# A change to a kernel

A Trainium2 kernel in raw Bass. Each change is traced through the code before it is run; then its result is given, and at the end why.

## The inputs

The reference program's inputs, by name, type and shape:

~~~text
x: float32 [64, 256, 256]
adj: float32 [256, 256]
L0_gnn_W1: float32 [256, 512]
L0_gnn_W2: float32 [512, 1024]
L0_gnn_W3: float32 [1024, 256]
L1_gnn_W1: float32 [256, 128]
L1_gnn_b1: float32 [128]
L1_gnn_W2: float32 [128, 256]
L1_gnn_b2: float32 [256]
~~~

## The kernel

This version passes the check below. Parts that the changes do not touch are left out, as marked.

~~~python
from contextlib import ExitStack
import concourse.bass as bass
from concourse import mybir
F32 = mybir.dt.float32
ALU = mybir.AluOpType
ACT = mybir.ActivationFunctionType
AX = mybir.AxisListType
P = 128
N = 256
NB = N // P
LAST = N - 2
KS = 15
ROUNDS = 5
REFINE = 2
UNROLL = 15
LN_EPS = 1e-5
HOUSE = 12
TURN = 4 * UNROLL + 4
STURM = TURN * ((N - 1) // UNROLL) + 9
VTURN = 3 * UNROLL + 4
S_UNITS = 8
CONSTS = 13
STEPS = 18
FRAG = 4
LEVELS = 4
NEAR = 1e-12
DEFLATE = 0.45 * 8 * 2.0 ** -24 / 2 ** 0.5
def gnn_spectral_kernel(nc, x, adj, g_w1, g_w2, g_w3, s_w1, s_b1, s_w2, s_b2, out):
    B = x.shape[0]
    F = x.shape[2]
    H1 = g_w1.shape[1]
    H2 = g_w2.shape[1]
    HS = s_w1.shape[1]
# ... lines 34 to 36 left out
    x1_dram = nc.dram_tensor("x1_dram", (B, N, F), F32, kind="Internal").ap()
    x1rows = x1_dram.rearrange("n (b p) f -> n p b f", p=P)
    with ExitStack() as ctx:
        def sb(name, shape):
            return ctx.enter_context(nc.sbuf_tensor(name, shape, F32))
        def pb(name, shape):
            return ctx.enter_context(nc.psum_tensor(name, shape, F32))
        def sem(name):
            return ctx.enter_context(nc.semaphore(name))
        ones = sb("ones", [P, P])
        ident = sb("ident", [P, NB, N])
        below = sb("below", [P, NB, N])
        cut = sb("cut", [P, KS])
        index = sb("index", [P, NB])
        w1 = sb("w1", [P, FB, H1])
        w2 = sb("w2", [P, H1B, H2])
        w3 = sb("w3", [P, H2B, F])
# ... lines 54 to 65 left out
        A = sb("A", [P, NB, N])
        tmp = sb("tmp", [P, NB, N])
        QT = sb("QT", [P, NB, N])
        prod = sb("prod", [P, NB, N])
        small = sb("small", [P, 16, NB])
        xe = sb("xe", [P, NB, 2])
        u = sb("u", [P, NB])
        un = sb("un", [P, NB])
        pn = sb("pn", [P, NB])
# ... lines 75 to 77 left out
        Db = sb("Db", [P, N])
        ne2 = sb("ne2", [P, N])
        Eabs = sb("Eabs", [P, N])
        points = sb("points", [P, NB, KS])
        piv = sb("piv", [P, UNROLL + 1, NB * KS])
        negs = sb("negs", [P, UNROLL, NB * KS])
        nec = sb("nec", [P, UNROLL])
        pinv = sb("pinv", [P, NB * KS])
        cnt = sb("cnt", [P, NB * KS])
        below_j = sb("below_j", [P, NB, KS])
        found = sb("found", [P, NB])
        lo = sb("lo", [P, NB])
        step = sb("step", [P, 1])
        lam = sb("lam", [P, NB])
        ext = sb("ext", [P, 8])
        Y = sb("Y", [P, N, NB])
# ... lines 94 to 106 left out
        Z = sb("Z", [P, NB, N])
# ... lines 108 to 112 left out
        T = sb("T", [P, NB, N])
        R = sb("R", [P, NB, N])
        E = sb("E", [P, NB, N])
# ... lines 116 to 119 left out
        U = sb("U", [P, NB, N])
        UT = sb("UT", [P, NB, N])
# ... lines 122 to 138 left out
        ps = [pb(f"ps{i}", [P, 512]) for i in range(8)]
        p_sc, p_p, p_u, p_g = ps[0], ps[1], ps[2], ps[3]
# ... lines 141 to 146 left out
        consts, transposed, deg_ready, deg_root = sem("consts"), sem("transposed"), sem("deg_ready"), sem("deg_root")
        dis_ready, dis_rows, qt_init, setup_v = sem("dis_ready"), sem("dis_rows"), sem("qt_init"), sem("setup_v")
        col_ready, dots, root, house_v = sem("col_ready"), sem("dots"), sem("root"), sem("house_v")
        u_ready, pcol, prow, urow = sem("u_ready"), sem("pcol"), sem("prow"), sem("urow")
        pn_ready, kappa, grow, qprod, qt_done = sem("pn_ready"), sem("kappa"), sem("grow"), sem("qprod"), sem("qt_done")
        un_ready, dots_sb = sem("un_ready"), sem("dots_sb")
        diag_ready, diag_rows, tri_v, sturm_v, vec_v = sem("diag_ready"), sem("diag_rows"), sem("tri_v"), sem("sturm_v"), sem("vec_v")
        lam_ready, lam_top, z_root_in, z_root = sem("lam_ready"), sem("lam_top"), sem("z_root_in"), sem("z_root")
        z_ready, z_turned, zt_ready, u_made, u_saved, ut_saved = (
            sem("z_ready"), sem("z_turned"), sem("zt_ready"), sem("u_made"), sem("u_saved"), sem("ut_saved"))
        ln_sum, ln_mean, ln_sq, ln_p, h_ready = sem("ln_sum"), sem("ln_mean"), sem("ln_sq"), sem("ln_p"), sem("h_ready")
        gram, tz_ready, e_ready, ze_ready = sem("gram"), sem("tz_ready"), sem("e_ready"), sem("ze_ready")
        w_ready, ln2_p, s_evac = sem("w_ready"), sem("ln2_p"), sem("s_evac")
        unit, evac, x1_ready, x1_saved = sem("unit"), sem("evac"), sem("x1_ready"), sem("x1_saved")
        ln2_v, h2_ready = sem("ln2_v"), sem("h2_ready")
        s_unit, s_agg, s_hid, s_out, fin_ready, stored = (
            sem("s_unit"), sem("s_agg"), sem("s_hid"), sem("s_out"), sem("fin_ready"), sem("stored"))
        LN_AT = (3, 10)
        FROM_ONE = (qprod, house_v, sturm_v, vec_v, evac, x1_ready, s_unit, s_out, fin_ready)
        primer = sb("primer", [P, len(FROM_ONE)])
        block = ctx.enter_context(nc.Block())
        def blocks(k0):
            return range(1 if k0 + 1 >= P else 0, NB)
        WITH_STEPS = LAST // STEPS
        GROUPS = [(0, 3), (3, 6), (6, 8), (8, 11), (11, WITH_STEPS)]
        TAIL = range(STEPS * WITH_STEPS, LAST)
        PAIRS = B // 2
        UNITS = [(s, j, q) for s, parts in
                 (("agg", 1), ("hid", NB), ("agg2", H1B // 2), ("hid2", H2B // 2), ("g3", 1), ("res", 1))
                 for j in range(2) for q in range(parts)]
        NU = len(UNITS)
        AT = {n: i for i, n in enumerate(UNITS)}
        PARTS = {"agg": 1, "hid": 1, "agg2": 1, "hid2": 2, "g3": 4, "res": 1}
        FRAGS = [(i, p, PARTS[st]) for i, (st, _, _) in enumerate(UNITS) for p in range(PARTS[st])]
        ENDS = [[i] if p == n - 1 else [] for i, p, n in FRAGS]
        assert len(FRAGS) == 2 * STEPS
        @block.sync
        def _(sp):
            sp.dma_start(adj_sb[:, :, :], adj.rearrange("(b p) n -> p b n", p=P)).then_inc(load_adj, 16)
            for dst, src in ((w1, g_w1), (w2, g_w2), (w3, g_w3), (v1, s_w1)):
                sp.dma_start(dst[:, :, :], src.rearrange("(b p) n -> p b n", p=P)).then_inc(load_w, 16)
            sp.dma_start(v2[:, :], s_w2).then_inc(load_w, 16)
            sp.dma_start(c1[:, :], s_b1.rearrange("(p o) -> p o", o=1)).then_inc(load_w, 16)
            sp.dma_start(c2[:, :], s_b2.rearrange("(o n) -> o n", o=1).to_broadcast([P, F])).then_inc(load_w, 16)
            def load(dst, sems, pair):
                for j in range(2):
                    sp.dma_start(dst[:, j, :, :], xrows[bass.ds(2 * pair + j, 1), :, :, :]
                                 .rearrange("o p b f -> p (o b) f")).then_inc(sems[j], 16)
            def save_pair(pair):
                sp.wait_ge(x1_ready, 2 * pair + 3)
                for j in range(2):
                    sp.dma_start(x1rows[bass.ds(2 * pair + j, 1), :, :, :].rearrange("o p b f -> p (o b) f"),
                                 xr[:, j, :, :]).then_inc(x1_saved, 16)
                sp.wait_ge(x1_saved, 32 * pair + 32)
# ... lines 201 to 212 left out
            def load_one(b, slot):
                sp.dma_start(xin[:, slot, :, :], x1rows[bass.ds(b, 1), :, :, :]
                             .rearrange("o p b f -> p (o b) f")).then_inc(load_x1[slot], 16)
            def store_one(b, slot):
                sp.wait_ge(fin_ready, b + 2)
                sp.dma_start(outrows[bass.ds(b, 1), :, :, :].rearrange("o p b f -> p (o b) f"),
                             xin[:, slot, :, :]).then_inc(stored, 16)
                sp.wait_ge(stored, 16 * b + 16)
# ... lines 221 to 229 left out
        def _(pool):
            pool.memset(ones[:, :], 1.0).then_inc(consts, 1)
            pool.memset(below[:, :, :], 1.0).then_inc(consts, 1)
            pool.memset(ident[:, :, :], 0.0).then_inc(consts, 1)
            pool.memset(mhalf[:, :], -0.5).then_inc(consts, 1)
            pool.memset(Eb[:, :], 0.0).then_inc(consts, 1)
            for i, value in enumerate((-1.0 / F, 1.0 / F, LN_EPS, -1.0)):
                pool.memset(coef[:, i, :], value).then_inc(consts, 1)
            for i, first in enumerate(FROM_ONE):
                pool.memset(primer[:, i:i + 1], 0.0).then_inc(first, 1)
            pool.wait_ge(consts, 9)
            pool.affine_select(out=ident[:, :, :], in_=ident[:, :, :], compare_op=ALU.not_equal, fill=1.0, base=0,
                               pattern=[[P, NB], [-1, N]], channel_multiplier=1).then_inc(consts, 1)
            pool.affine_select(out=below[:, :, :], in_=below[:, :, :], compare_op=ALU.is_gt, fill=0.0, base=0,
                               pattern=[[P, NB], [-1, N]], channel_multiplier=1).then_inc(consts, 1)
            pool.iota(cut[:, :], pattern=[[1, KS]], base=1, channel_multiplier=0,
                      allow_small_or_imprecise_dtypes=True).then_inc(consts, 1)
            pool.iota(index[:, :], pattern=[[P, NB]], base=0, channel_multiplier=1,
                      allow_small_or_imprecise_dtypes=True).then_inc(consts, 1)
            pool.wait_ge(consts, CONSTS)
            pool.tensor_copy(QT[:, :, :], ident[:, :, :]).then_inc(qt_done, 1)
            def add_product(k, b0):
                pool.wait_ge(qprod, k + 2)
                pool.wait_ge(qt_done, k + 1)
                pool.tensor_tensor(QT[:, b0:NB, :], QT[:, b0:NB, :], prod[:, b0:NB, :], ALU.add).then_inc(qt_done, 1)
            def ln_minus_mean(pair, j):
                st = stat[:, j, :, :]
                n = 2 * pair + j
                pool.wait_ge(ln_sum, n + 1)
                pool.tensor_tensor(st[:, 1, :], st[:, 0, :], coef[:, 0, :], ALU.mult).then_inc(ln_mean, 1)
            def ln_scale(pair, j):
                st = stat[:, j, :, :]
                n = 2 * pair + j
                pool.wait_ge(ln_sq, n + 1)
                pool.tensor_tensor(st[:, 3, :], st[:, 2, :], coef[:, 1, :], ALU.mult).then_inc(ln_p, 1)
                pool.wait_ge(ln_p, 4 * n + 1)
                pool.tensor_tensor(st[:, 3, :], st[:, 3, :], coef[:, 2, :], ALU.add).then_inc(ln_p, 1)
                pool.wait_ge(ln_p, 4 * n + 2)
                pool.tensor_tensor(st[:, 4, :], st[:, 3, :], mhalf[:, :], ALU.pow).then_inc(ln_p, 1)
                pool.wait_ge(ln_p, 4 * n + 3)
                pool.tensor_tensor(st[:, 5, :], st[:, 1, :], st[:, 4, :], ALU.mult).then_inc(ln_p, 1)
            def add_x(pair, j):
                pool.wait_ge(load_xr[j], 16 * pair + 16)
                pool.wait_ge(evac, NU * pair + AT["res", j, 0] + 2)
                pool.tensor_tensor(xr[:, j, :, :], xr[:, j, :, :], res[:, j, :, :], ALU.add).then_inc(x1_ready, 1)
# ... lines 275 to 297 left out
            def ln2_scalars(pair, s):
                b = 2 * pair + s
                pool.wait_ge(ln2_v, 4 * NB * pair + 4 * NB)
                pool.tensor_tensor(rs[:, s, 0, :], mv[:, s, :, 1], coef[:, 2, :], ALU.add).then_inc(ln2_p, 1)
                pool.wait_ge(ln2_p, 4 * b + 1)
                pool.tensor_tensor(rs[:, s, 1, :], rs[:, s, 0, :], mhalf[:, :], ALU.pow).then_inc(ln2_p, 1)
                pool.wait_ge(ln2_p, 4 * b + 2)
                pool.tensor_tensor(rs[:, s, 2, :], mv[:, s, :, 0], rs[:, s, 1, :], ALU.mult).then_inc(ln2_p, 1)
                pool.wait_ge(ln2_p, 4 * b + 3)
                pool.tensor_tensor(rs[:, s, 3, :], rs[:, s, 2, :], coef[:, 3, :], ALU.mult).then_inc(ln2_p, 1)
# ... lines 308 to 311 left out
        def _(act):
            act.wait_ge(deg_ready, 1)
            act.activation(small[:, 3, :], small[:, 2, :], ACT.Sqrt).then_inc(deg_root, 1)
            def step_root(k):
                act.wait_ge(dots_sb, k + 1)
                act.activation(sc[:, 0:1], sc[:, 8:9], ACT.Sqrt, bias=tiny[:, 0:1]).then_inc(root, 1)
            def step_product(k, bl):
                act.wait_ge(grow, k + 1)
                act.wait_ge(un_ready, k + 1)
                act.wait_ge(qt_done, k + 1)
                for b in bl:
                    ins = act.activation(prod[:, b, :], p_g[:, 0:N], ACT.Copy, scale=un[:, b:b + 1])
                ins.then_inc(qprod, 1)
            def ln_sums(pair, j):
                act.wait_ge(load_xl[j], 16 * pair + 16)
                for b in range(NB):
                    ins = act.activation(h[:, j, b, :], xl[:, j, b, :], ACT.Copy, accum_out=stat[:, j, 0, b:b + 1])
                ins.then_inc(ln_sum, 1)
            def ln_squares(pair, j):
                act.wait_ge(ln_mean, 2 * pair + j + 1)
                for b in range(NB):
                    ins = act.activation(h[:, j, b, :], xl[:, j, b, :], ACT.Square,
                                         bias=stat[:, j, 1, b:b + 1], accum_out=stat[:, j, 2, b:b + 1])
                ins.then_inc(ln_sq, 1)
            def ln_apply(pair, j):
                act.wait_ge(ln_p, 4 * (2 * pair + j) + 4)
                for b in range(NB):
                    ins = act.activation(h[:, j, b, :], xl[:, j, b, :], ACT.Relu,
                                         bias=stat[:, j, 5, b:b + 1], scale=stat[:, j, 4, b:b + 1])
                ins.then_inc(h_ready, 1)
            LN = (ln_sums, ln_squares, ln_apply)
            def evacuate(pair, i):
                stage, j, q = UNITS[i]
                dst = {"agg": lambda: aggT[:, j, :, :], "hid": lambda: hid[:, j, q:q + 1, :],
                       "agg2": lambda: agg2T[:, j, 2 * q:2 * q + 2, :],
                       "hid2": lambda: hid2T[:, j, 2 * q:2 * q + 2, :],
                       "g3": lambda: g3[:, j, :, :], "res": lambda: res[:, j, :, :]}[stage]()
                act.wait_ge(unit, NU * pair + i + 1)
                if stage == "res":
                    act.wait_ge(x1_ready, 2 * pair + j + 1)
                act.activation(dst.rearrange("p a n -> p (a n)"), ring[i % 4][:, :],
                               ACT.Relu if stage in ("hid", "hid2") else ACT.Copy).then_inc(evac, 1)
# ... lines 354 to 373 left out
            def pair_body(pair, more):
                for i in range(NU):
                    evacuate(pair, i)
                    for j in range(2):
                        if more and AT["hid2", j, 0] <= i < AT["hid2", j, 0] + len(LN):
                            LN[i - AT["hid2", j, 0]](pair + 1, j)
# ... lines 380 to 404 left out
        def _(dve):
            count = [0]
            def link(ins):
                count[0] += 1
                ins.then_inc(setup_v, 1)
                dve.wait_ge(setup_v, count[0])
            link(dve.memset(tiny[:, :], 1e-30))
            dve.memset(xe[:, :, :], 0.0).then_inc(setup_v, 1)
            dve.memset(u[:, :], 0.0).then_inc(setup_v, 1)
            dve.memset(un[:, :], 0.0).then_inc(setup_v, 1)
            count[0] += 3
            dve.wait_ge(transposed, 1)
            dve.wait_ge(load_adj, 16)
            dve.wait_ge(consts, CONSTS)
            link(dve.tensor_copy(adjT[:, :, :].rearrange("p b n -> p (b n)"), ps[7][:, :]))
            dve.tensor_tensor(weightT[:, :, :], adjT[:, :, :], adjT[:, :, :], ALU.mult).then_inc(w_ready, 1)
# ... lines 421 to 424 left out
            link(dve.tensor_tensor(small[:, 1, :], small[:, 1, :], small[:, 0, :], ALU.subtract))
            dve.tensor_scalar(small[:, 2, :], small[:, 1, :], 1e-30, None, ALU.max).then_inc(deg_ready, 1)
            dve.wait_ge(deg_root, 1)
            link(dve.reciprocal(small[:, 4, :], small[:, 3, :]))
# ... lines 429 to 432 left out
            link(dve.tensor_scalar(small[:, 6, :], small[:, 1, :], 0.0, None, ALU.is_gt))
            dve.tensor_tensor(small[:, 7, :], small[:, 4, :], small[:, 6, :], ALU.mult).then_inc(dis_ready, 1)
            dve.wait_ge(dis_ready, 1)
            link(dve.tensor_scalar(small[:, 8, :], small[:, 7, :], -0.5, None, ALU.mult))
            link(dve.tensor_tensor(small[:, 9, :], small[:, 7, :], small[:, 1, :], ALU.mult))
            link(dve.tensor_tensor(small[:, 9, :], small[:, 9, :], small[:, 7, :], ALU.mult))
            link(dve.tensor_scalar(small[:, 9, :], small[:, 9, :], -1.0, None, ALU.add))
            dve.wait_ge(dis_rows, 1)
            for b in range(NB):
                link(dve.scalar_tensor_tensor(tmp[:, b, :], tmp[:, b, :], small[:, 8, b:b + 1], p_p[:, 0:N],
# ... lines 443 to 446 left out
            def householder(k, k0, bl):
                b0 = bl[0]
                def done(i):
                    dve.wait_ge(house_v, HOUSE * k + i + 1)
                def at(ins):
                    ins.then_inc(house_v, 1)
                dve.wait_ge(house_v, HOUSE * k + 1)
                dve.tensor_tensor(xe[:, b0:NB, 0], A[:, b0:NB, bass.ds(k, 1)].squeeze(2),
                                  below[:, b0:NB, bass.ds(k, 1)].squeeze(2), ALU.mult).then_inc(col_ready, 1)
                dve.wait_ge(dots, k + 1)
                dve.tensor_copy(sc[:, 8:10], p_sc[:, 0:2]).then_inc(dots_sb, 1)
# ... lines 458 to 466 left out
                dve.scalar_tensor_tensor(u[:, b0:NB], xe[:, b0:NB, 1], sc[:, 4:5], xe[:, b0:NB, 0],
                                         ALU.mult, ALU.subtract).then_inc(u_ready, 1)
                at(dve.tensor_scalar(sc[:, 5:6], sc[:, 9:10], sc[:, 4:5], sc[:, 4:5], ALU.subtract, ALU.mult))
                done(5)
# ... lines 471 to 473 left out
                dve.wait_ge(u_ready, k + 1)
                dve.tensor_scalar(un[:, b0:NB], u[:, b0:NB], sc[:, 6:7], None, ALU.mult).then_inc(un_ready, 1)
                at(dve.tensor_copy(xe[:, b0:NB, 1], ident[:, b0:NB, bass.ds(k + 2, 1)].squeeze(2)))
                at(dve.tensor_copy(Eb[:, bass.ds(k, 1)], sc[:, 4:5]))
                dve.wait_ge(pcol, k + 1)
                dve.tensor_scalar(pn[:, b0:NB], p_sc[:, 8 + b0:8 + NB], sc[:, 6:7], None,
                                  ALU.mult).then_inc(pn_ready, 1)
                dve.wait_ge(prow, k + 1)
                dve.wait_ge(un_ready, k + 1)
                for b in bl:
                    ins = dve.scalar_tensor_tensor(A[:, b, k0:N], p_p[:, k0:N], un[:, b:b + 1], A[:, b, k0:N],
                                                   ALU.mult, ALU.add)
                at(ins)
                dve.wait_ge(kappa, k + 1)
# ... lines 488 to 492 left out
                done(11)
                dve.wait_ge(urow, k + 1)
                for b in bl:
                    ins = dve.scalar_tensor_tensor(A[:, b, k0:N], p_u[:, k0:N], w[:, b:b + 1], A[:, b, k0:N],
# ... lines 497 to 504 left out
            dve.wait_ge(house_v, HOUSE * LAST + 1)
            dve.tensor_tensor(tmp[:, :, :], A[:, :, :], ident[:, :, :], ALU.mult).then_inc(diag_ready, 1)
            dve.wait_ge(diag_rows, 1)
            link(dve.tensor_copy(Db[:, :], p_p[:, 0:N]))
# ... lines 509 to 522 left out
            for b in range(NB):
                link(dve.tensor_copy(lo[:, b:b + 1], ext[:, 4:5]))
            link(dve.scalar_tensor_tensor(step[:, :], ext[:, 3:4], 2.0, ext[:, 2:3], ALU.mult, ALU.add))
            W = NB * KS
            with dve.Fori(0, ROUNDS) as r:
                base = r * STURM + 1
                def done(i):
                    dve.wait_ge(sturm_v, base + i)
                def at(ins):
                    ins.then_inc(sturm_v, 1)
                done(0)
                at(dve.tensor_scalar(step[:, :], step[:, :], 1.0 / (KS + 1), None, ALU.mult))
                done(1)
                at(dve.scalar_tensor_tensor(points[:, :, :], cut[:, :].unsqueeze(1).to_broadcast([P, NB, KS]),
                                            step[:, 0:1], lo[:, :].unsqueeze(2).to_broadcast([P, NB, KS]),
                                            ALU.mult, ALU.add))
                done(2)
                pts = points[:, :, :].rearrange("p a c -> p (a c)")
                at(dve.tensor_scalar(piv[:, UNROLL, :], pts, Db[:, 0:1], -1.0, ALU.subtract, ALU.mult))
                at(dve.memset(negs[:, :, :], 0.0))
                done(4)
                at(dve.tensor_scalar(negs[:, 0, :], piv[:, UNROLL, :], 0.0, None, ALU.is_lt))
                with dve.Fori(0, (N - 1) // UNROLL) as g:
                    turn = base + 5 + TURN * g
                    dve.wait_ge(sturm_v, turn)
                    dve.tensor_scalar(nec[:, :], ne2[:, bass.ds(g * UNROLL, UNROLL)], 1.0, None,
                                      ALU.mult).then_inc(sturm_v, 1)
                    dve.tensor_copy(piv[:, 0, :], piv[:, UNROLL, :]).then_inc(sturm_v, 1)
                    dve.wait_ge(sturm_v, turn + 2)
                    dve.tensor_tensor(piv[:, 1:UNROLL + 1, :],
                                      Db[:, bass.ds(g * UNROLL + 1, UNROLL)].unsqueeze(2).to_broadcast([P, UNROLL, W]),
                                      pts.unsqueeze(1).to_broadcast([P, UNROLL, W]), ALU.subtract).then_inc(sturm_v, 1)
                    for c in range(UNROLL):
                        for a in range(NB):
                            dve.wait_ge(sturm_v, turn + 3 + (2 * NB * c - NB + a + 1 if c else 0))
                            dve.reciprocal(pinv[:, a * KS:a * KS + KS],
                                           piv[:, c, a * KS:a * KS + KS]).then_inc(sturm_v, 1)
                        for a in range(NB):
                            dve.wait_ge(sturm_v, turn + 3 + 2 * NB * c + a + 1)
                            dve.scalar_tensor_tensor(piv[:, c + 1, a * KS:a * KS + KS], pinv[:, a * KS:a * KS + KS],
                                                     nec[:, c:c + 1], piv[:, c + 1, a * KS:a * KS + KS],
                                                     ALU.mult, ALU.add).then_inc(sturm_v, 1)
                    dve.wait_ge(sturm_v, turn + TURN - 1)
                    dve.scalar_tensor_tensor(negs[:, :, :], piv[:, 1:UNROLL + 1, :], 0.0, negs[:, :, :],
                                             ALU.is_lt, ALU.add).then_inc(sturm_v, 1)
                M = 5 + TURN * ((N - 1) // UNROLL) - 1
                done(M + 1)
                at(dve.tensor_reduce(cnt[:, :], negs[:, :, :].rearrange("p i c -> p c i"), AX.X, ALU.add))
                done(M + 2)
                at(dve.tensor_tensor(below_j[:, :, :], cnt[:, :].rearrange("p (a c) -> p a c", a=NB),
                                     index[:, :].unsqueeze(2).to_broadcast([P, NB, KS]), ALU.is_le))
                done(M + 3)
                at(dve.tensor_reduce(found[:, :], below_j[:, :, :], AX.X, ALU.add))
                done(M + 4)
                at(dve.scalar_tensor_tensor(lo[:, :], found[:, :], step[:, 0:1], lo[:, :], ALU.mult, ALU.add))
            dve.wait_ge(sturm_v, STURM * ROUNDS + 1)
            dve.scalar_tensor_tensor(lam[:, :], step[:, 0:1].to_broadcast([P, NB]), 0.5, lo[:, :],
                                     ALU.mult, ALU.add).then_inc(lam_ready, 1)
            dve.wait_ge(lam_ready, 1)
# ... lines 582 to 588 left out
            with dve.Fori(0, (N - 1) // UNROLL) as g:
                turn = VTURN * g + 1
                dve.wait_ge(vec_v, turn)
                dve.tensor_scalar(qc[:, :, :], Qfb[:, bass.ds(g * UNROLL, UNROLL + 1), :], 1.0, None,
                                  ALU.mult).then_inc(vec_v, 1)
                dve.tensor_scalar(nefc[:, :, :], NEfb[:, bass.ds(g * UNROLL, UNROLL), :], 1.0, None,
                                  ALU.mult).then_inc(vec_v, 1)
                for c in range(UNROLL):
                    def done(j):
                        dve.wait_ge(vec_v, turn + 2 + 3 * c + j)
                    done(0)
                    dve.reciprocal(rc[:, c, :], qc[:, c, :]).then_inc(vec_v, 1)
                    done(1)
                    dve.scalar_tensor_tensor(guard[:, :], rc[:, c, :], 1e20, nefc[:, c, :],
                                             ALU.min, ALU.mult).then_inc(vec_v, 1)
                    done(2)
                    dve.tensor_tensor(qc[:, c + 1, :], qc[:, c + 1, :], guard[:, :], ALU.add).then_inc(vec_v, 1)
                dve.wait_ge(vec_v, turn + VTURN - 2)
                dve.tensor_scalar(Qfb[:, bass.ds(g * UNROLL + 1, UNROLL), :], qc[:, 1:UNROLL + 1, :], 1.0, None,
                                  ALU.mult).then_inc(vec_v, 1)
# ... lines 609 to 628 left out
            link(dve.tensor_tensor(Zsq[:, :, :], Z[:, :, :], Z[:, :, :], ALU.mult))
            dve.tensor_reduce(nrm[:, 0, :], Zsq[:, :, :], AX.X, ALU.add).then_inc(z_root_in, 1)
            dve.wait_ge(z_root, 1)
            link(dve.reciprocal(nrm[:, 2, :], nrm[:, 1, :]))
# ... lines 633 to 635 left out
            for b in range(NB):
# ... lines 637 to 640 left out
                link(dve.tensor_tensor(T[:, b, 0:N - 1], T[:, b, 0:N - 1], tmp[:, b, 0:N - 1], ALU.add))
            dve.wait_ge(lam_top, 1)
            link(dve.tensor_copy(lamrow[:, :], ps[3][:, 0:N]))
            for b in range(NB):
# ... lines 645 to 647 left out
            link(dve.reciprocal(winv[:, :, :], tmp[:, :, :]))
            dve.tensor_copy(thr[:, 1:2], lamrow[:, N - 1:N]).then_inc(z_ready, 1)
            dve.wait_ge(z_ready, 1)
            def flat(t):
                return t[:, :, :].rearrange("p b n -> p (b n)")
            dve.wait_ge(z_turned, 1)
            dve.tensor_copy(flat(Zt), ps[0][:, :]).then_inc(zt_ready, 1)
            for n in range(REFINE):
                dve.wait_ge(gram, 2 * n + 1)
                link(dve.tensor_copy(flat(up), ps[2][:, :]))
                dve.tensor_tensor(flat(R), flat(ident), ps[1][:, :], ALU.subtract).then_inc(tz_ready, 1)
                dve.wait_ge(tz_ready, n + 1)
                for b in range(NB):
# ... lines 661 to 664 left out
                link(dve.scalar_tensor_tensor(tmp[:, :, :], R[:, :, :], 0.5 * NEAR, tmp[:, :, :], ALU.mult, ALU.add))
                dve.tensor_tensor(E[:, :, :], tmp[:, :, :], winv[:, :, :], ALU.mult).then_inc(e_ready, 1)
                dve.wait_ge(ze_ready, n + 1)
                link(dve.tensor_tensor(flat(Zt), flat(Zt), ps[1][:, :], ALU.add))
                dve.tensor_tensor(flat(Z), flat(Z), ps[2][:, :], ALU.add).then_inc(zt_ready, 1)
            dve.wait_ge(zt_ready, REFINE + 1)
            link(dve.tensor_tensor(Zsq[:, :, :], Z[:, :, :], Z[:, :, :], ALU.mult))
# ... lines 672 to 710 left out
            def statistics(j, slot, turn):
                dve.wait_ge(load_x1[slot], 16 * turn + 16)
                for r in range(NB):
                    dve.bn_stats(bn[:, j, r, :], xin[:, slot, r, :]).then_inc(ln2_v, 1)
            def aggregate(j):
                for r in range(NB):
                    dve.bn_aggr(mv[:, j, r, :], bn[:, j, r, :]).then_inc(ln2_v, 1)
            def add_bias(pair, j):
                dve.wait_ge(s_unit, S_UNITS * pair + 6 + j)
                dve.tensor_tensor(so[:, j, :, :], p2[j][2][:, :].rearrange("p (a n) -> p a n", a=NB),
                                  c2[:, :].unsqueeze(1).to_broadcast([P, NB, F]), ALU.add).then_inc(s_out, 1)
            def add_x1(pair, j, slot):
                dve.wait_ge(s_unit, S_UNITS * pair + 8 + j)
                dve.tensor_tensor(xin[:, slot, :, :], p2[j][3][:, :].rearrange("p (a n) -> p a n", a=NB),
                                  xin[:, slot, :, :], ALU.add).then_inc(fin_ready, 1)
# ... lines 726 to 749 left out
        def _(pe):
            pe.wait_ge(consts, CONSTS)
            pe.wait_ge(load_adj, 16)
            for b in range(NB):
# ... lines 754 to 756 left out
            ins.then_inc(transposed, 1)
            def spread(dst, col, rhs, bl):
                for b in bl:
                    ins = pe.matmul(dst, col(b).to_broadcast([P, P]), rhs(b), start=b == bl[0], stop=b == bl[-1])
                return ins
            pe.wait_ge(dis_ready, 1)
            spread(p_p[:, 0:N], lambda b: small[:, 7, b:b + 1], lambda b: ident[:, b, :], range(NB)).then_inc(dis_rows, 1)
            def group(dst, terms):
                return [(dst, a, b, n == 0, n == len(terms) - 1) for n, (a, b) in enumerate(terms)]
            def unit_matmuls(i):
                stage, j, q = UNITS[i]
                bank = ring[i % 4]
                half = [bank[:, 0:N], bank[:, N:2 * N]]
                if stage == "agg":
                    return sum([group(half[f], [(h[:, j, b, P * f:P * f + P], weightT[:, b, :]) for b in range(NB)])
                                for f in range(FB)], [])
                if stage == "hid":
                    return group(bank[:, :], [(aggT[:, j, f, P * q:P * q + P], w1[:, f, :]) for f in range(FB)])
                if stage == "agg2":
                    return sum([group(half[c], [(hid[:, j, b, P * (2 * q + c):P * (2 * q + c) + P], weightT[:, b, :])
                                                for b in range(NB)]) for c in range(2)], [])
                if stage == "hid2":
                    return sum([group(half[c], [(w2[:, d, P * (2 * q + c):P * (2 * q + c) + P], agg2T[:, j, d, :])
                                                for d in range(H1B)]) for c in range(2)], [])
                if stage == "g3":
                    return sum([group(half[m], [(hid2T[:, j, d, P * m:P * m + P], w3[:, d, :]) for d in range(H2B)])
                                for m in range(NB)], [])
                return sum([group(half[m], [(weightT[:, b, P * m:P * m + P], g3[:, j, b, :]) for b in range(NB)])
                            for m in range(NB)], [])
            BEFORE = {"hid": "agg", "agg2": "hid", "hid2": "agg2", "g3": "hid2", "res": "g3"}
            def fragment(pair, f):
                i, part, parts = FRAGS[f]
                stage, j, _ = UNITS[i]
                if part == 0 and stage == "agg":
                    pe.wait_ge(h_ready, 2 * pair + j + 1)
                    pe.wait_ge(evac, NU * pair + 1)
                elif part == 0:
                    need = max(n for n, (st, jj, _) in enumerate(UNITS) if st == BEFORE[stage] and jj == j)
                    pe.wait_ge(evac, NU * pair + max(need, i - 4) + 2)
                mms = unit_matmuls(i)
                n = len(mms) // parts
                for dst, a, b, start, stop in mms[n * part:n * part + n]:
                    ins = pe.matmul(dst, a, b, start=start, stop=stop)
                if part == parts - 1:
                    ins.then_inc(unit, 1)
            def step_dots(k, bl):
                pe.wait_ge(col_ready, k + 1)
                spread(p_sc[:, 0:2], lambda b: xe[:, b, 0:1], lambda b: xe[:, b, :], bl).then_inc(dots, 1)
            def step_products(k, k0, bl):
                pe.wait_ge(u_ready, k + 1)
                for m in bl:
                    for b in bl:
                        ins = pe.matmul(p_sc[:, 8 + m:9 + m], A[:, b, P * m:P * m + P], u[:, b:b + 1],
                                        start=b == bl[0], stop=b == bl[-1])
                ins.then_inc(pcol, 1)
                spread(p_p[:, k0:N], lambda b: u[:, b:b + 1], lambda b: A[:, b, k0:N], bl).then_inc(prow, 1)
                pe.wait_ge(pn_ready, k + 1)
                spread(p_sc[:, 4:5], lambda b: pn[:, b:b + 1], lambda b: u[:, b:b + 1], bl).then_inc(kappa, 1)
                spread(p_u[:, k0:N], lambda b: u[:, b:b + 1], lambda b: ident[:, b, k0:N], bl).then_inc(urow, 1)
                pe.wait_ge(qt_done, k + 1)
                spread(p_g[:, 0:N], lambda b: u[:, b:b + 1], lambda b: QT[:, b, :], bl).then_inc(grow, 1)
            pe.wait_ge(load_w, 16 * 7)
            pe.wait_ge(w_ready, 1)
# ... lines 820 to 833 left out
                pe.matmul(p_p[:, 0:N], ones[:, :], tmp[:, b, :], start=b == 0, stop=b == NB - 1)
            pe.matmul(p_sc[:, 5:6], A[:, NB - 1, N - 2:N - 1].to_broadcast([P, P]), ident[:, NB - 1, N - 1:N],
                      start=True, stop=True).then_inc(diag_rows, 1)
            with pe.Fori(WITH_STEPS, PAIRS) as t:
                for f in range(len(FRAGS)):
                    fragment(t, f)
            pe.wait_ge(lam_ready, 1)
            for b in range(NB):
                ins = pe.matmul(ps[3][:, P * b:P * b + P], lam[:, b:b + 1].to_broadcast([P, P]), ident[:, 0, 0:P],
                                start=True, stop=True)
            ins.then_inc(lam_top, 1)
            def turn_z():
                for b in range(NB):
                    for c in range(NB):
                        ins = pe.transpose(ps[0][:, N * c + P * b:N * c + P * b + P], Z[:, b, P * c:P * c + P],
                                           ident[:, 0, 0:P])
                ins.then_inc(z_turned, 1)
            def product(bank, lhs, rhs):
                for m in range(NB):
                    for b in range(NB):
                        ins = pe.matmul(bank[:, N * m:N * m + N], lhs[:, b, P * m:P * m + P], rhs[:, b, :],
                                        start=b == 0, stop=b == NB - 1)
                return ins
            pe.wait_ge(z_ready, 1)
            turn_z()
            for n in range(REFINE):
                pe.wait_ge(zt_ready, n + 1)
                product(ps[1], Zt, Zt)
                product(ps[2], T, Zt).then_inc(gram, 1)
                pe.wait_ge(tz_ready, n + 1)
                product(ps[0], Zt, up).then_inc(gram, 1)
                pe.wait_ge(e_ready, n + 1)
                product(ps[1], Z, E)
                product(ps[2], E, Z).then_inc(ze_ready, 1)
            pe.wait_ge(z_ready, 2)
            turn_z()
            pe.wait_ge(zt_ready, REFINE + 2)
            pe.wait_ge(qt_done, LAST + 1)
            product(ps[1], QT, Zt)
            product(ps[2], Zt, QT).then_inc(u_made, 1)
            pe.wait_ge(u_saved, 2)
            def run(mms):
                for dst, a, b, start, stop in mms:
                    ins = pe.matmul(dst, a, b, start=start, stop=stop)
                return ins
# ... lines 879 to 897 left out
_INS = ["x", "adj", "L0_gnn_W1", "L0_gnn_W2", "L0_gnn_W3", "L1_gnn_W1", "L1_gnn_b1", "L1_gnn_W2", "L1_gnn_b2"]
_OUTS = [((64, 256, 256), "float32")]
def kernel(**inputs):
# ... lines 901 to 906 left out
    for name in _INS:
        a = _np.ascontiguousarray(inputs[name])
        arrays[f"in_{name}_dram"] = a
        args.append(nc.dram_tensor(f"in_{name}_dram", a.shape, _mybir.dt.from_np(a.dtype), kind="ExternalInput").ap())
    for i, (shape, dtype) in enumerate(_OUTS):
        dt = _mybir.dt.from_np(_np.dtype(dtype))
        args.append(nc.dram_tensor(f"out_{i}_dram", shape, dt, kind="ExternalOutput").ap())
# ... lines 914 to 917 left out
~~~

## The check

Each version is built for the chip and then run in the instruction-level simulator with its race detector on. The run must end, and the outputs must be finite and agree with the reference within bounds. A version can fail by a data race, a semaphore race, a deadlock, NaN or inf, wrong values, a read of memory that it has not written, or a refusal by the build. The simulator fills memory that was never written with NaN and refuses most reads of bytes that still belong to an earlier tile.

## Change 1, to the kernel above

~~~diff
--- before.py
+++ after.py
@@ -9,17 +9,19 @@
 N = 256
 NB = N // P
 LAST = N - 2
-KS = 15
-ROUNDS = 5
+C0 = 16
+KS = 20
+ROUNDS = 2
 REFINE = 2
 UNROLL = 15
 LN_EPS = 1e-5
 HOUSE = 12
 TURN = 4 * UNROLL + 4
-STURM = TURN * ((N - 1) // UNROLL) + 9
+STURM0 = TURN * ((N - 1) // UNROLL) + 5
+STURM = STURM0 + 4
 VTURN = 3 * UNROLL + 4
 S_UNITS = 8
-CONSTS = 13
+CONSTS = 14
 STEPS = 18
 FRAG = 4
 LEVELS = 4
@@ -47,6 +49,10 @@
         ident = sb("ident", [P, NB, N])
         below = sb("below", [P, NB, N])
         cut = sb("cut", [P, KS])
+        cut0 = sb("cut0", [P, C0])
+        points0 = sb("points0", [P, C0])
+        cnt0 = sb("cnt0", [P, C0])
+        found0 = sb("found0", [P, NB, 4])
         index = sb("index", [P, NB])
         w1 = sb("w1", [P, FB, H1])
         w2 = sb("w2", [P, H1B, H2])
@@ -155,6 +161,7 @@
         z_ready, z_turned, zt_ready, u_made, u_saved, ut_saved = (
             sem("z_ready"), sem("z_turned"), sem("zt_ready"), sem("u_made"), sem("u_saved"), sem("ut_saved"))
         ln_sum, ln_mean, ln_sq, ln_p, h_ready = sem("ln_sum"), sem("ln_mean"), sem("ln_sq"), sem("ln_p"), sem("h_ready")
+        cnt_ready, cnt_rows = sem("cnt_ready"), sem("cnt_rows")
         gram, tz_ready, e_ready, ze_ready = sem("gram"), sem("tz_ready"), sem("e_ready"), sem("ze_ready")
         w_ready, ln2_p, s_evac = sem("w_ready"), sem("ln2_p"), sem("s_evac")
         unit, evac, x1_ready, x1_saved = sem("unit"), sem("evac"), sem("x1_ready"), sem("x1_saved")
@@ -171,6 +178,7 @@
         GROUPS = [(0, 3), (3, 6), (6, 8), (8, 11), (11, WITH_STEPS)]
         TAIL = range(STEPS * WITH_STEPS, LAST)
         PAIRS = B // 2
+        FIRST_ROUND = WITH_STEPS + 3
         UNITS = [(s, j, q) for s, parts in
                  (("agg", 1), ("hid", NB), ("agg2", H1B // 2), ("hid2", H2B // 2), ("g3", 1), ("res", 1))
                  for j in range(2) for q in range(parts)]
@@ -243,6 +251,8 @@
             pool.affine_select(out=below[:, :, :], in_=below[:, :, :], compare_op=ALU.is_gt, fill=0.0, base=0,
                                pattern=[[P, NB], [-1, N]], channel_multiplier=1).then_inc(consts, 1)
             pool.iota(cut[:, :], pattern=[[1, KS]], base=1, channel_multiplier=0,
+                      allow_small_or_imprecise_dtypes=True).then_inc(consts, 1)
+            pool.iota(cut0[:, :], pattern=[[1, C0]], base=1, channel_multiplier=C0,
                       allow_small_or_imprecise_dtypes=True).then_inc(consts, 1)
             pool.iota(index[:, :], pattern=[[P, NB]], base=0, channel_multiplier=1,
                       allow_small_or_imprecise_dtypes=True).then_inc(consts, 1)
@@ -408,6 +418,8 @@
                 count[0] += 1
                 ins.then_inc(setup_v, 1)
                 dve.wait_ge(setup_v, count[0])
+            def flat(t):
+                return t[:, :, :].rearrange("p b n -> p (b n)")
             link(dve.memset(tiny[:, :], 1e-30))
             dve.memset(xe[:, :, :], 0.0).then_inc(setup_v, 1)
             dve.memset(u[:, :], 0.0).then_inc(setup_v, 1)
@@ -481,7 +493,7 @@
                 dve.wait_ge(prow, k + 1)
                 dve.wait_ge(un_ready, k + 1)
                 for b in bl:
-                    ins = dve.scalar_tensor_tensor(A[:, b, k0:N], p_p[:, k0:N], un[:, b:b + 1], A[:, b, k0:N],
+                    ins = dve.scalar_tensor_tensor(A[:, b, k0:N], p_p[:, k0:N], u[:, b:b + 1], A[:, b, k0:N],
                                                    ALU.mult, ALU.add)
                 at(ins)
                 dve.wait_ge(kappa, k + 1)
@@ -523,59 +535,78 @@
             for b in range(NB):
                 link(dve.tensor_copy(lo[:, b:b + 1], ext[:, 4:5]))
             link(dve.scalar_tensor_tensor(step[:, :], ext[:, 3:4], 2.0, ext[:, 2:3], ALU.mult, ALU.add))
-            W = NB * KS
+            def sturm_counts(base, pts, chains, width):
+                W = chains * width
+                def at(ins):
+                    ins.then_inc(sturm_v, 1)
+                dve.wait_ge(sturm_v, base)
+                at(dve.tensor_scalar(piv[:, UNROLL, 0:W], pts, Db[:, 0:1], -1.0, ALU.subtract, ALU.mult))
+                at(dve.memset(negs[:, :, 0:W], 0.0))
+                dve.wait_ge(sturm_v, base + 2)
+                at(dve.tensor_scalar(negs[:, 0, 0:W], piv[:, UNROLL, 0:W], 0.0, None, ALU.is_lt))
+                with dve.Fori(0, (N - 1) // UNROLL) as g:
+                    turn = base + 3 + TURN * g
+                    dve.wait_ge(sturm_v, turn)
+                    at(dve.tensor_scalar(nec[:, :], ne2[:, bass.ds(g * UNROLL, UNROLL)], 1.0, None, ALU.mult))
+                    at(dve.tensor_copy(piv[:, 0, 0:W], piv[:, UNROLL, 0:W]))
+                    dve.wait_ge(sturm_v, turn + 2)
+                    at(dve.tensor_tensor(piv[:, 1:UNROLL + 1, 0:W],
+                                         Db[:, bass.ds(g * UNROLL + 1, UNROLL)].unsqueeze(2)
+                                         .to_broadcast([P, UNROLL, W]),
+                                         pts.unsqueeze(1).to_broadcast([P, UNROLL, W]), ALU.subtract))
+                    for c in range(UNROLL):
+                        for a in range(chains):
+                            lane = slice(a * width, a * width + width)
+                            dve.wait_ge(sturm_v, turn + 3 + (4 * c - chains + a + 1 if c else 0))
+                            ins = dve.reciprocal(pinv[:, lane], piv[:, c, lane])
+                            ins.then_inc(sturm_v, 2 // chains)
+                        for a in range(chains):
+                            lane = slice(a * width, a * width + width)
+                            dve.wait_ge(sturm_v, turn + 3 + 4 * c + (a + 1) * 2 // chains)
+                            ins = dve.scalar_tensor_tensor(piv[:, c + 1, lane], pinv[:, lane], nec[:, c:c + 1],
+                                                           piv[:, c + 1, lane], ALU.mult, ALU.add)
+                            ins.then_inc(sturm_v, 2 // chains)
+                    dve.wait_ge(sturm_v, turn + TURN - 1)
+                    at(dve.scalar_tensor_tensor(negs[:, :, 0:W], piv[:, 1:UNROLL + 1, 0:W], 0.0, negs[:, :, 0:W],
+                                                ALU.is_lt, ALU.add))
+                dve.wait_ge(sturm_v, base + STURM0 - 2)
+                at(dve.tensor_reduce(cnt[:, 0:W], negs[:, :, 0:W].rearrange("p i c -> p c i"), AX.X, ALU.add))
+            link(dve.tensor_scalar(step[:, :], step[:, :], 1.0 / (P * C0 + 1), None, ALU.mult))
+            dve.scalar_tensor_tensor(points0[:, :], cut0[:, :], step[:, 0:1], ext[:, 4:5].to_broadcast([P, C0]),
+                                     ALU.mult, ALU.add).then_inc(sturm_v, 1)
+            sturm_counts(2, points0[:, :], 1, C0)
+            dve.wait_ge(sturm_v, STURM0 + 1)
+            dve.tensor_copy(cnt0[:, :], cnt[:, 0:C0]).then_inc(cnt_ready, 1)
+            dve.wait_ge(cnt_rows, 1)
+            for q in range(4):
+                for a in range(NB):
+                    ins = dve.tensor_scalar(flat(tmp), ps[q][:, :], index[:, a:a + 1], None, ALU.is_le, ALU.add,
+                                            accum_out=found0[:, a, q:q + 1])
+                    link(ins)
+            link(dve.tensor_reduce(found[:, :], found0[:, :, :], AX.X, ALU.add))
+            link(dve.scalar_tensor_tensor(lo[:, :], found[:, :], step[:, 0:1], lo[:, :], ALU.mult, ALU.add))
             with dve.Fori(0, ROUNDS) as r:
-                base = r * STURM + 1
+                base = r * STURM + STURM0 + 2
                 def done(i):
                     dve.wait_ge(sturm_v, base + i)
                 def at(ins):
                     ins.then_inc(sturm_v, 1)
                 done(0)
-                at(dve.tensor_scalar(step[:, :], step[:, :], 1.0 / (KS + 1), None, ALU.mult))
+                dve.tensor_scalar(step[:, :], step[:, :], 1.0 / (KS + 1), None, ALU.mult).then_inc(sturm_v, 1)
                 done(1)
                 at(dve.scalar_tensor_tensor(points[:, :, :], cut[:, :].unsqueeze(1).to_broadcast([P, NB, KS]),
                                             step[:, 0:1], lo[:, :].unsqueeze(2).to_broadcast([P, NB, KS]),
                                             ALU.mult, ALU.add))
-                done(2)
-                pts = points[:, :, :].rearrange("p a c -> p (a c)")
-                at(dve.tensor_scalar(piv[:, UNROLL, :], pts, Db[:, 0:1], -1.0, ALU.subtract, ALU.mult))
-                at(dve.memset(negs[:, :, :], 0.0))
-                done(4)
-                at(dve.tensor_scalar(negs[:, 0, :], piv[:, UNROLL, :], 0.0, None, ALU.is_lt))
-                with dve.Fori(0, (N - 1) // UNROLL) as g:
-                    turn = base + 5 + TURN * g
-                    dve.wait_ge(sturm_v, turn)
-                    dve.tensor_scalar(nec[:, :], ne2[:, bass.ds(g * UNROLL, UNROLL)], 1.0, None,
-                                      ALU.mult).then_inc(sturm_v, 1)
-                    dve.tensor_copy(piv[:, 0, :], piv[:, UNROLL, :]).then_inc(sturm_v, 1)
-                    dve.wait_ge(sturm_v, turn + 2)
-                    dve.tensor_tensor(piv[:, 1:UNROLL + 1, :],
-                                      Db[:, bass.ds(g * UNROLL + 1, UNROLL)].unsqueeze(2).to_broadcast([P, UNROLL, W]),
-                                      pts.unsqueeze(1).to_broadcast([P, UNROLL, W]), ALU.subtract).then_inc(sturm_v, 1)
-                    for c in range(UNROLL):
-                        for a in range(NB):
-                            dve.wait_ge(sturm_v, turn + 3 + (2 * NB * c - NB + a + 1 if c else 0))
-                            dve.reciprocal(pinv[:, a * KS:a * KS + KS],
-                                           piv[:, c, a * KS:a * KS + KS]).then_inc(sturm_v, 1)
-                        for a in range(NB):
-                            dve.wait_ge(sturm_v, turn + 3 + 2 * NB * c + a + 1)
-                            dve.scalar_tensor_tensor(piv[:, c + 1, a * KS:a * KS + KS], pinv[:, a * KS:a * KS + KS],
-                                                     nec[:, c:c + 1], piv[:, c + 1, a * KS:a * KS + KS],
-                                                     ALU.mult, ALU.add).then_inc(sturm_v, 1)
-                    dve.wait_ge(sturm_v, turn + TURN - 1)
-                    dve.scalar_tensor_tensor(negs[:, :, :], piv[:, 1:UNROLL + 1, :], 0.0, negs[:, :, :],
-                                             ALU.is_lt, ALU.add).then_inc(sturm_v, 1)
-                M = 5 + TURN * ((N - 1) // UNROLL) - 1
+                sturm_counts(base + 2, points[:, :, :].rearrange("p a c -> p (a c)"), NB, KS)
+                M = STURM0 + 1
+                done(M)
+                at(dve.tensor_tensor(below_j[:, :, :], cnt[:, 0:NB * KS].rearrange("p (a c) -> p a c", a=NB),
+                                     index[:, :].unsqueeze(2).to_broadcast([P, NB, KS]), ALU.is_le))
                 done(M + 1)
-                at(dve.tensor_reduce(cnt[:, :], negs[:, :, :].rearrange("p i c -> p c i"), AX.X, ALU.add))
+                at(dve.tensor_reduce(found[:, :], below_j[:, :, :], AX.X, ALU.add))
                 done(M + 2)
-                at(dve.tensor_tensor(below_j[:, :, :], cnt[:, :].rearrange("p (a c) -> p a c", a=NB),
-                                     index[:, :].unsqueeze(2).to_broadcast([P, NB, KS]), ALU.is_le))
-                done(M + 3)
-                at(dve.tensor_reduce(found[:, :], below_j[:, :, :], AX.X, ALU.add))
-                done(M + 4)
                 at(dve.scalar_tensor_tensor(lo[:, :], found[:, :], step[:, 0:1], lo[:, :], ALU.mult, ALU.add))
-            dve.wait_ge(sturm_v, STURM * ROUNDS + 1)
+            dve.wait_ge(sturm_v, STURM * ROUNDS + STURM0 + 2)
             dve.scalar_tensor_tensor(lam[:, :], step[:, 0:1].to_broadcast([P, NB]), 0.5, lo[:, :],
                                      ALU.mult, ALU.add).then_inc(lam_ready, 1)
             dve.wait_ge(lam_ready, 1)
@@ -648,8 +679,6 @@
             link(dve.reciprocal(winv[:, :, :], tmp[:, :, :]))
             dve.tensor_copy(thr[:, 1:2], lamrow[:, N - 1:N]).then_inc(z_ready, 1)
             dve.wait_ge(z_ready, 1)
-            def flat(t):
-                return t[:, :, :].rearrange("p b n -> p (b n)")
             dve.wait_ge(z_turned, 1)
             dve.tensor_copy(flat(Zt), ps[0][:, :]).then_inc(zt_ready, 1)
             for n in range(REFINE):
@@ -759,8 +788,12 @@
                 for b in bl:
                     ins = pe.matmul(dst, col(b).to_broadcast([P, P]), rhs(b), start=b == bl[0], stop=b == bl[-1])
                 return ins
+            def row(dst, col, bl):
+                for b in bl:
+                    ins = pe.transpose(dst[:, P * b:P * b + P], col(b).to_broadcast([P, P]), ident[:, 0, 0:P])
+                return ins
             pe.wait_ge(dis_ready, 1)
-            spread(p_p[:, 0:N], lambda b: small[:, 7, b:b + 1], lambda b: ident[:, b, :], range(NB)).then_inc(dis_rows, 1)
+            row(p_p, lambda b: small[:, 7, b:b + 1], range(NB)).then_inc(dis_rows, 1)
             def group(dst, terms):
                 return [(dst, a, b, n == 0, n == len(terms) - 1) for n, (a, b) in enumerate(terms)]
             def unit_matmuls(i):
@@ -809,10 +842,10 @@
                         ins = pe.matmul(p_sc[:, 8 + m:9 + m], A[:, b, P * m:P * m + P], u[:, b:b + 1],
                                         start=b == bl[0], stop=b == bl[-1])
                 ins.then_inc(pcol, 1)
-                spread(p_p[:, k0:N], lambda b: u[:, b:b + 1], lambda b: A[:, b, k0:N], bl).then_inc(prow, 1)
                 pe.wait_ge(pn_ready, k + 1)
                 spread(p_sc[:, 4:5], lambda b: pn[:, b:b + 1], lambda b: u[:, b:b + 1], bl).then_inc(kappa, 1)
-                spread(p_u[:, k0:N], lambda b: u[:, b:b + 1], lambda b: ident[:, b, k0:N], bl).then_inc(urow, 1)
+                row(p_p, lambda b: pn[:, b:b + 1], bl).then_inc(prow, 1)
+                row(p_u, lambda b: u[:, b:b + 1], bl).then_inc(urow, 1)
                 pe.wait_ge(qt_done, k + 1)
                 spread(p_g[:, 0:N], lambda b: u[:, b:b + 1], lambda b: QT[:, b, :], bl).then_inc(grow, 1)
             pe.wait_ge(load_w, 16 * 7)
@@ -834,14 +867,19 @@
                 pe.matmul(p_p[:, 0:N], ones[:, :], tmp[:, b, :], start=b == 0, stop=b == NB - 1)
             pe.matmul(p_sc[:, 5:6], A[:, NB - 1, N - 2:N - 1].to_broadcast([P, P]), ident[:, NB - 1, N - 1:N],
                       start=True, stop=True).then_inc(diag_rows, 1)
-            with pe.Fori(WITH_STEPS, PAIRS) as t:
+            with pe.Fori(WITH_STEPS, FIRST_ROUND) as t:
+                for f in range(len(FRAGS)):
+                    fragment(t, f)
+            pe.wait_ge(cnt_ready, 1)
+            for c in range(C0):
+                ins = pe.transpose(ps[c // 4][:, P * (c % 4):P * (c % 4) + P], cnt0[:, c:c + 1].to_broadcast([P, P]),
+                                   ident[:, 0, 0:P])
+            ins.then_inc(cnt_rows, 1)
+            with pe.Fori(FIRST_ROUND, PAIRS) as t:
                 for f in range(len(FRAGS)):
                     fragment(t, f)
             pe.wait_ge(lam_ready, 1)
-            for b in range(NB):
-                ins = pe.matmul(ps[3][:, P * b:P * b + P], lam[:, b:b + 1].to_broadcast([P, P]), ident[:, 0, 0:P],
-                                start=True, stop=True)
-            ins.then_inc(lam_top, 1)
+            row(ps[3], lambda b: lam[:, b:b + 1], range(NB)).then_inc(lam_top, 1)
             def turn_z():
                 for b in range(NB):
                     for c in range(NB):
~~~

### Trace

1. The hunks in order:
 - Constants: `KS` 20, `ROUNDS` 2, new `C0` 16, `STURM0`, `STURM`, `CONSTS` 14.
 - SBUF: `cut0`, `points0`, `cnt0`, `found0`.
 - Semaphores `cnt_ready`, `cnt_rows`; constant `FIRST_ROUND`.
 - Pool: iota into `cut0`.
 - DVE: `flat` moves up; the first update of `A` takes `u` in place of `un`.
 - DVE: `sturm_counts`, a first pass over 2048 points, reads of `ps[0..3]`, and the rounds with new `sturm_v` bases.
 - PE: `row` for `dis_rows`, `prow`, `urow`, `lam_top`; `spread` for `prow` goes; the pair loop splits around 16 transposes into `ps[0..3]`.

2. Is `CONSTS` right? Pool issues 5 memsets, 4 `coef` memsets, 2 selects and now 3 iotas on `consts`: 9 + 2 + 3 = 14. `pool.wait_ge(consts, 9)` still precedes the first select. `cut0[p, c]` is 1 + 16p + c, so 1 to 2048, written before any engine passes `CONSTS`. This closes.

3. Does the first update of `A` keep its value? Before, it added `un` times the row of `u`ᵀ`A`, with `un` = `u`·`sc[6]`. Now `p_p` holds the row of `pn` = `sc[6]`·(`A u`), multiplied by `u`. With `A` symmetric the product is the same. A transpose computes `in.T @ identity`, so a broadcast column gives every partition the row of its values.

4. Which columns of `p_p` does `row` fill? For each b in `bl` it fills 128b to 128b+127, while DVE reads `k0:N`. `blocks(k0)` drops block 0 from k0 = 127. The deciding call lines are left out; `GROUPS` times `STEPS` suggests starts 0, 54, 108, 144, 198. With 108 both blocks are filled; with 144 only block 1 is needed. Only k0 = 127 would leave a column unfilled, and no printed number gives it.

5. Can PE overwrite `p_p` or read `pn` too early? `pe.wait_ge(pn_ready, k + 1)` precedes both `kappa` and `row(p_p, ...)`. The previous reader of `p_p` is DVE's update in step k-1, and DVE begins step k with `dve.wait_ge(house_v, HOUSE * k + 1)` before it raises `col_ready`. DVE waits `prow` before the update, and `pcol` before `pn`, so PE's reads of `A` are finished. Nothing in the new order waits backwards.

6. Are the banks for the counts free? The 16 transposes fill `ps[c // 4]`, columns 128·(c%4), so c = 0 lands in `ps[0]` 0..127, c = 7 in `ps[1]` 384..511, c = 15 in `ps[3]` 384..511. PE waits `cnt_ready` first, which DVE raises after its reads of `p_p`. `ps[3]` was last read by ACT in `step_product`; PE's fragments for pairs 14 to 16 wait on `evac` from later ACT work, though the ACT loop itself is left out. DVE reads after `cnt_rows`, and `lam_top` rewrites `ps[3]` only after `lam_ready`. The `ring` definition is left out.

7. Is the first narrowing right in value? Points are `ext[4]` + j·step for j 1..2048, with step divided by 2049. `found` is the number of counts ≤ index, and `lo` moves by that times step. That is the same rule as in the rounds. `tensor_scalar` with `accum_out` sums 512 entries into one `found0` slot; each is followed by a `link` wait. The inputs of `tensor_scalar` are one PSUM tensor and a pointer scalar, which the Trainium skill's PSUM page permits.

8. Do the waits inside `sturm_counts` match its increments? Take `chains` = 1, base 2. `sturm_v` is 1 from the primer, and `points0` makes it 2.
 - Opening: two increments to 4, wait base + 2 = 4, one more to 5 = base + 3.
 - Trip g = 0, turn 5: three increments to 8 = turn + 3. c = 0: reciprocal waits 8, adds 2 to 10; the update waits turn + 3 + 2 = 10, adds 2 to 12. c = 1 waits turn + 3 + 4 - 1 + 1 = 12. c = 7 waits turn + 31. c = 14 ends at turn + 63 = turn + `TURN` - 1, and `negs` makes turn + 64.
 - Middle trip g = 8 starts at 5 + 512 = 517; the last, g = 16, at 5 + 1024 = 1029 and ends at 1093.
 - `base + STURM0 - 2` = 2 + 1093 - 2 = 1093, met. The reduce makes 1094.
 So the helper adds 3 + 17·64 + 1 = 1092. With `chains` = 2 the steps are 1 each and c again adds 4, so the total is the same.
 The increment of 2 is unusual: the Trainium skill's overview says compute semaphores go by 1. Whether the builder enforces that is not shown, so it remains a possibility only.

9. What is `sturm_v` when the rounds begin? `dve.wait_ge(sturm_v, STURM0 + 1)` asks 1094, met. After it:
 - `dve.tensor_copy(cnt0...)` raises `cnt_ready`.
 - The 8 `tensor_scalar` instructions, the reduce into `found` and the update of `lo` go through `link`, which raises `setup_v`.
 None touches `sturm_v`, so it stays 1094. The scaling of `step` before `points0` also went through `link`.

10. What does round 0 ask? `base = r * STURM + STURM0 + 2` = 0 + 1093 + 2 = 1095, and `done(0)` is `dve.wait_ge(sturm_v, 1095)`. The next increment is on the `step` scaling behind that wait.
 Is the primer more than 1? `FROM_ONE` lists `sturm_v` once, and the old base was `r * STURM + 1` with old `STURM` 1097 = 5 + 1088 + 4, which fixes the start at 1 and excludes an extra increment in the left-out DVE lines that the diff does not alter.
 Is the excess taken up inside a round? The round adds 2 + 1092 + 3 = 1097 = `STURM`, with `M` = 1094 = 2 + 1092. A round is self-consistent and needs its start at exactly base. The start is one short.

11. Can another engine supply the missing increment? Pool's primer is the only other printed writer of `sturm_v`, and it is counted. DVE holds at 1095 with value 1094; its later instructions sit behind the wait, so `lam_ready` never rises. PE finishes its pairs and stops at `pe.wait_ge(lam_ready, 1)`.

12. Weighing: the stall at `done(0)` of round 0 occurs on every schedule. The increment of 2 could be refused at build, which would come earlier but rests on an unseen check. The other new accesses closed. The forecast is a hang on DVE waiting for `sturm_v` to reach 1095.

Verdict before the run: it deadlocks (chance of passing: 3 in 100).

### Result

The version deadlocked.

~~~text
DeadlockException: Deadlock detected!
simulate(): machine quiescent with 43 timeline(s) still parked — deadlock:
  core 0 I-1188: parked on SemWait { wait: SyncWait { sync_type: semaphore, id: 166, ant_name: Some("ln2_v"), wait_mode: sem_ge_reg, wait_value: None, wait_reg: Some("Pool_tmp_1185") }, receive_overhead_ns: 35 }
  core 0 I-13642: parked on SemWait { wait: SyncWait { sync_type: semaphore, id: 138, ant_name: Some("lam_ready"), wait_mode: sem_ge_imm, wait_value: Some(1), wait_reg: None }, receive_overhead_ns: 29 }
  core 0 I-13795: parked on SemWait { wait: SyncWait { sync_type: semaphore, id: 172, ant_name: Some("fin_ready"), wait_mode: sem_ge_reg, wait_value: None, wait_reg: Some("SP_tmp_152") }, receive_overhead_ns: 0 }
[cut]
~~~

## Trying a fix

Steps 9 to 11 found this fault. The line parked on `lam_ready` for 1 fits the PE wait of step 11; the `sturm_v` wait for 1095 is not in the printed part, as the message is cut. The missing increment belongs on the first update of `lo`.

~~~diff
--- before.py
+++ after.py
@@ -585,5 +585,6 @@
                     link(ins)
             link(dve.tensor_reduce(found[:, :], found0[:, :, :], AX.X, ALU.add))
-            link(dve.scalar_tensor_tensor(lo[:, :], found[:, :], step[:, 0:1], lo[:, :], ALU.mult, ALU.add))
+            dve.scalar_tensor_tensor(lo[:, :], found[:, :], step[:, 0:1], lo[:, :],
+                                     ALU.mult, ALU.add).then_inc(sturm_v, 1)
             with dve.Fori(0, ROUNDS) as r:
                 base = r * STURM + STURM0 + 2
~~~

The update of `lo` takes `sturm_v` from 1094 to 1095, so `done(0)` opens and also orders that update before `step` is scaled. Two rounds of 1097 end at 3289, exactly the final wait. `setup_v` loses one increment, but `link` counts only its own. Wrong values or a race in the rounds or in code behind them may have been hidden; the printed accesses close, so passing is likely. Chance of passing: 87 in 100.

The patched version passed the check.

The run confirms that the one increment closes the deadlock; the patched version was not run on a chip. It cures the fault: `done(0)` still orders the update of `lo` before `step` is scaled, and nothing of the change is given up. By the code, lowering `base` and the wait after the loop by one would also close it. The count that `link` waits for also holds three memsets, added outside it by `count[0] += 3`. The patched line raises neither that count nor `setup_v`, so the later `link` waits still match.

## Why change 1 failed

A wait for at least a count opens only if that many increments can arrive without passing the wait itself. The code's own semaphore arithmetic decides this. Before the change the base was `r * STURM + 1`, and the primer alone supplied that 1. A chip would hang too (not run); the Trainium skill's page on debugging hangs lists unsatisfiable semaphore waits as a cause.

The trace in hindsight. The forecast of a deadlock was right, and steps 8 to 11 decided it. Recounted, their figures hold.

The open doubt of step 8, the increment of 2, is settled for the check: the build made a program, and the patched version keeps `2 // chains`. The chip's view of it is not run. The patched version also keeps the transposes and bank use of steps 4 and 6, and the check accepts them. Step 4 rested on left-out call lines, and step 6 on the left-out `ring` definition and ACT loop. Step 10 inferred from the old constants that no left-out line adds to `sturm_v`; the pass after one added increment agrees.

To carry over. When work counted on a semaphore is put in front of a loop whose waits use a running base, add up every increment before the loop, the primer included, and compare the sum with the first wait and with the wait after the loop. An instruction that signals another semaphore adds nothing to that sum.
